# A change to a kernel

A Trainium2 kernel in raw Bass. Each change is traced through the code before it is run; then its result is given, and at the end why.

## The inputs

The reference program's inputs, by name, type and shape:

~~~text
x: float32 [4096, 128]
adj: float32 [4096, 4096]
L0_gnn_W1: float32 [128, 16]
L0_gnn_W2: float32 [16, 128, 128]
L0_gnn_b: float32 [16, 128]
L0_ffn_W_fx: float32 [512, 128]
L0_ffn_b_fx: float32 [512]
L0_ffn_W_x: float32 [512, 128]
L0_ffn_b_x: float32 [512]
L0_ffn_W_slice: float32 [64, 64]
L0_ffn_b_slice: float32 [64]
L0_ffn_temperature: float32 [1, 8, 1, 1]
L0_ffn_hy_in_w: float32 [1168, 512]
L0_ffn_hy_conv_w: float32 [640, 3]
L0_ffn_hy_conv_b: float32 [640]
L0_ffn_hy_dt_bias: float32 [8]
L0_ffn_hy_A_log: float32 [8]
L0_ffn_hy_D: float32 [8]
L0_ffn_hy_fcD_w: float32 [8, 512]
L0_ffn_hy_norm_w: float32 [512]
L0_ffn_hy_out_w: float32 [512, 512]
L0_ffn_out_w: float32 [128, 512]
L0_ffn_out_b: float32 [128]
L1_gnn_x2: float32 [4096, 128]
L1_gnn_eps1: float32 [1]
L1_gnn_eps2: float32 [1]
L1_gnn_W1: float32 [3, 128, 128]
L1_gnn_b1: float32 [3, 128]
L1_gnn_W2: float32 [3, 128, 128]
L1_gnn_b2: float32 [3, 128]
L1_gnn_Wm: float32 [128, 256]
L1_gnn_bm: float32 [128]
L1_ffn_Wr: float32 [128, 8]
L1_ffn_br: float32 [8]
L1_ffn_ln_g: float32 [8, 128]
L1_ffn_ln_b: float32 [8, 128]
L1_ffn_W1: float32 [8, 128, 512]
L1_ffn_b1: float32 [8, 512]
L1_ffn_W2: float32 [8, 512, 128]
L1_ffn_b2: float32 [8, 128]
~~~

## The kernel

This version passes the check below. Parts that the changes do not touch are left out, as marked.

~~~python
import concourse.bass as bass
from concourse import mybir
from contextlib import ExitStack
F32 = mybir.dt.float32
F32R = mybir.dt.float32r
I32 = mybir.dt.int32
ALU = mybir.AluOpType
ACT = mybir.ActivationFunctionType
AX = mybir.AxisListType.X
P = 128
N = 4096
D = 128
BW = 512
NB = N // BW
NT = N // P
TB = BW // P
UJ = 2
NU = NT // UJ
UW = UJ * BW
RING = 4
LEAD = 3
KG = 16
HEADS, HP, G = 8, 64, 64
HG = HEADS * G
HB = HG // P
DI = HEADS * HP
NIN = 2 * DI + 2 * 64 + 2 * HEADS
E = 8
HID = 512
HC = HID // P
STEPS = E * HC
VBANKS = ((3, 4), (1, 7))
PE_TAIL = {0: "layer 0, first", 1: "layer 0, second", 2: "layer 1, first", 3: "layer 1, second", 4: "layer 2, first",
           5: "layer 2, second", 7: "merge", 9: "turn", 19: "turn back", 21: "route", 28: "turn weights"}
ACT_TAIL = {1: "layer 0, first", 2: "layer 0, second", 3: "layer 1, first", 4: "layer 1, second", 5: "layer 2, first",
            6: "layer 2, second", 20: "keep normed", 23: "exponentials", 30: "store weights"}
DVE_TAIL = {8: "merge", 10: "statistics", 12: "root", 14: "second variance", 15: "second root", 17: "norm", 22: "route",
            25: "choose", 29: "keep weights"}
TW = D + 1
EPS = 1e-5
CW = P + 8 * 64 + 64 + P + 64
def build_network(nc, A, out_t, scratch_xn, scratch_w):
    ctx = ExitStack()
    with ctx:
        sems = {}
        def sem(name):
            if name not in sems:
                sems[name] = ctx.enter_context(nc.semaphore(name))
            return sems[name]
        T = {}
        def overlay(nbytes, *groups):
            for group in groups:
                with ExitStack() as st:
                    for name, shape, dt in group:
                        T[name] = st.enter_context(nc.sbuf_tensor("t_" + name, shape, dt))
            ctx.enter_context(nc.sbuf_tensor(f"region_{groups[0][0][0]}", [P, nbytes // 4], F32))
# ... lines 57 to 93 left out
        for name, shape in [("ident", [P, P]), ("stat", [P, TB, 6]), ("mv", [P, TB, 2]), ("ve", [P, TB]),
# ... lines 95 to 97 left out
            T[name] = ctx.enter_context(nc.sbuf_tensor("t_" + name, shape, F32))
# ... lines 99 to 110 left out
        ps = ctx.enter_context(nc.psum_tensor("ps", [P, 8, 512], F32))
        at = [0]
        def hs(n):
            at[0] += n
            return hsc[:, at[0] - n:at[0]]
# ... lines 116 to 140 left out
        XB, XNB = (g1, m1raw), (g2, m2raw)
# ... lines 142 to 144 left out
        MIXER = ["den", "rden", "norm", "slices_ps", "slices", "st_ps", "st", "in_ps", "pad", "tap0", "tap1", "tap2",
# ... lines 146 to 149 left out
        def mixer_after(eng, step):
            eng.wait_ge(sem("mixer"), MIXER.index(step) + 1)
        def mixer_done(ins):
            ins.then_inc(sem("mixer"), 1)
        block = ctx.enter_context(nc.Block())
        def lo_sem(u):
            return sem("rest_pool") if u % 4 == 3 else sem("rest_dve")
        def lo_val(blk, u):
            return 4 * blk + u // 4 + 1 if u % 4 == 3 else 12 * blk + 3 * (u // 4) + u % 4 + 1
        def before(blk, u, n):
            return (blk, u - n) if u >= n else (None if isinstance(blk, int) and blk == 0 else (blk - 1, u - n + NU))
        def after(blk, u, n):
            return (blk, u + n) if u + n < NU else (blk + 1, u + n - NU)
        def split_act(act, blk, u):
            s = u % RING
            act.wait_ge(sem(f"raw_in{s}"), 16 * (4 * blk + u // 4 + 1))
            prev = before(blk, u, RING)
            if prev:
                act.wait_ge(sem("unit_used"), NU * prev[0] + prev[1] + 1)
            nc.scalar.activation(ah[:, s, :], raw[:, s, :], ACT.Copy).then_inc(sem("rounded"), 1)
        def split_rest(eng, which, blk, u):
            if (u % 4 == 3) != (which is nc.gpsimd):
                return
            s = u % RING
            eng.wait_ge(sem("rounded"), NU * blk + u + 1)
            which.tensor_tensor(al[:, s, :], raw[:, s, :], ah[:, s, :].bitcast(F32), ALU.subtract).then_inc(lo_sem(u), 1)
        def load_unit(sp, blk, ib, u):
            s = u % RING
            prev = before(blk, u, RING)
            if prev:
                sp.wait_ge(lo_sem(prev[1]), lo_val(*prev))
            sp.dma_start(raw[:, s, :], A["adjt"][ib, u]).then_inc(sem(f"raw_in{s}"), 16)
        def mm3(o, wh, wl, mh, ml, start, stop):
            nc.tensor.matmul(o, wh, mh, start=start, stop=False)
            nc.tensor.matmul(o, wh, ml, start=False, stop=False)
            return nc.tensor.matmul(o, wl, mh, start=False, stop=stop)
        def transposes(src, bank, name):
            for q in range(TB):
                last = nc.tensor.transpose(ps[:, bank, q * P:(q + 1) * P], src[:, q * P:(q + 1) * P], ident[:])
            last.then_inc(sem(name), 1)
        def own(ins, tag):
            return ins.then_inc(sem(tag + "_own"), 1)
        def own_step(dve, k, tag, per, n):
            dve.wait_ge(sem(tag + "_own"), per * k + n)
        def ln_stats(dve, k, src, tag, per=5):
            for q in range(TB):
                last = nc.vector.bn_stats(stat[:, q, :], src(q))
            own(last, tag)
            own_step(dve, k, tag, per, 1)
            nc.vector.memset(pause[:], 0.0)
            for q in range(TB):
                last = nc.vector.bn_aggr(mv[:, q, :], stat[:, q, :])
            own(last, tag)
            own_step(dve, k, tag, per, 2)
            nc.vector.tensor_scalar(ve[:], mv[:, :, 1], EPS, None, ALU.add).then_inc(sem(tag + "_ve"), 1)
        def ln_guess(act, k, tag, v, first):
            act.wait_ge(sem(tag + "_ve"), k + 1)
            nc.scalar.activation(lnv[:], v, ACT.Ln).then_inc(sem(tag + "_ln"), 1)
            act.wait_ge(sem(tag + "_ln"), k + 1)
            nc.scalar.activation(first, lnv[:], ACT.Exp, scale=-0.5).then_inc(sem(tag + "_guess"), 1)
        def ln_newton(dve, k, tag, v, first, t1, t2, root, own_tag=None, per=5, n=3):
            o = own_tag or tag
            dve.wait_ge(sem(tag + "_guess"), k + 1)
            own(nc.vector.scalar_tensor_tensor(t1, first, -0.5, first, ALU.mult, ALU.mult), o)
            own_step(dve, k, o, per, n)
            own(nc.vector.tensor_tensor(t2, t1, v, ALU.mult), o)
            own_step(dve, k, o, per, n + 1)
            own(nc.vector.scalar_tensor_tensor(root, t2, 1.5, first, ALU.add, ALU.mult), o)
            own_step(dve, k, o, per, n + 2)
        def ln_apply(src, dst, root, name):
            for q in range(TB):
                last = nc.vector.tensor_scalar(dst(q), src(q), mv[:, q, 0:1], root[:, q:q + 1], ALU.subtract, ALU.mult)
            last.then_inc(sem(name), 1)
        @block.sync
        def _(sp):
            def load(dst, src, name):
                sp.dma_start(dst, src).then_inc(sem(name), 16)
            nodes = A["x"].rearrange("(t p) d -> p t d", p=P)
            load(x_n[:, 0:TB], nodes[:, 0:TB], "x_in0")
            load(ident[:], A["cst"][:, 0:P], "ident_in")
            load(w2raw[:], A["w2"], "w2_in")
            load(w1t[:], A["w1t"], "prep_in")
            load(gb[:], A["gb"], "prep_in")
            load(wx[:], A["wx"].rearrange("(b p) d -> p b d", p=P), "prep_in")
            load(wslt[:], A["wslt"], "prep_in")
            load(bxc[:], A["bx"], "prep_in")
            load(bsl[:], A["bslice"].partition_broadcast(P), "prep_in")
            load(tempb[:], A["temp"].partition_broadcast(P), "prep_in")
            load(x_n[:, TB:], nodes[:, TB:], "x_in")
            load(res[:], A["xt"], "xt_in")
            small = [(outb[:], A["outb"].rearrange("(p o) -> p o", o=1)), (bmc[:], A["bm"].rearrange("(p o) -> p o", o=1)),
                     (gbias[:, 0:3], A["gb1"]), (gbias[:, 3:6], A["gb2"]),
                     (epsb[:, 0:1], A["eps1"].partition_broadcast(P)), (epsb[:, 1:2], A["eps2"].partition_broadcast(P)),
                     (lngb[:, 0, :], A["lng"]), (lngb[:, 1, :], A["lnb"]),
                     (b1c[:], A["b1"]), (wr[:], A["wr"]), (brb[:], A["br"].partition_broadcast(P)),
                     (low[:], A["cst"][:, CW - 64:CW]), (b2c[:], A["b2"])]
            for dst, src in small:
                load(dst, src, "small_in")
            sp.wait_ge(sem("prep_done"), 1)
            sp.wait_ge(sem("w2_split"), 1)
            for u in range(NU):
                load_unit(sp, 0, 0, u)
            with sp.Fori(1, NB) as ib:
                for u in range(NU):
                    load_unit(sp, ib, ib, u)
            sp.wait_ge(sem("unit_used"), NU * NB)
            for dst, src in [(wfxt[:], A["wfxt"]), (bfx[:], A["bfx"].rearrange("(o n) -> o n", o=1)),
# ... lines 257 to 265 left out
                             (x2raw[:], A["x2"].rearrange("(t p) d -> p t d", p=P))]:
                load(dst, src, "mixer_in")
            mixer_after(sp, "msl")
            def second(blk, ib, begin=0):
                for u in range(begin, NU):
                    load_unit(sp, blk, ib, u)
                    if u == 5:
                        if not isinstance(ib, int) or ib > 0:
                            sp.wait_ge(sem("m1_rest"), ib)
                            sp.wait_ge(sem("m2_rest"), ib)
                            sp.wait_ge(sem("b1_used"), ib)
                        load(m1raw[:], A["m1"][ib], "m_in")
                        load(m2raw[:], A["m2"][ib], "m_in")
            for u in range(RING):
                load_unit(sp, NB, 0, u)
            sp.wait_ge(sem("out_ps"), NB)
            load(mlp[:], A["mlpw"], "mlp_in")
            sp.wait_ge(sem("xn_rest"), NB)
            sp.wait_ge(sem("res2_ok"), NB)
            second(NB, 0, RING)
            with sp.Fori(1, NB) as ib:
                second(ib + NB, ib)
            def load_block(b):
                if not isinstance(b, int) or b > 0:
                    sp.wait_ge(sem("wb_in"), 16 * b)
                    sp.wait_ge(sem("mx_rest"), b)
                sp.wait_ge(sem("xn_stored"), 16 * (b + 1))
                sp.wait_ge(sem("w_stored"), 16 * (b + 1))
                if not isinstance(b, int) or b > 1:
                    sp.wait_ge(sem("weighted"), E * (b - 1))
                load(xnr[:], scratch_xn[:, bass.ts(b, BW)], "xnr_in")
                load(wb[:, b % 2, :, :], scratch_w[:, bass.ts(b, BW)].partition_broadcast(P), "wb_in")
            def store_block(b):
                sp.wait_ge(sem("added"), (E - 1) * (b + 1))
                sp.dma_start(out_t[:, bass.ts(b, BW)], total[:]).then_inc(sem("out_done"), 16)
# ... lines 301 to 303 left out
            store_block(0)
            with sp.Fori(2, NB) as b:
                load_block(b)
                store_block(b - 1)
            store_block(NB - 1)
            sp.wait_ge(sem("out_done"), 16 * NB)
        @block.tensor
        def _(pe):
            def fold():
                pe.wait_ge(sem("bias_cols"), 1)
                for h in range(HEADS):
                    o, b = HP * (h % 2), h // 2
                    nc.tensor.matmul(ps[:, VBANKS[0][h % 2], b * G:(b + 1) * G], wx[o:o + HP, b, :], wslt[o:o + HP, :],
                                     start=True, stop=True)
                for h in range(HEADS):
                    o, b = HP * (h % 2), h // 2
                    last = nc.tensor.matmul(ps[:, VBANKS[1][h % 2], b * G:(b + 1) * G], bxb[o:o + HP, b, :],
                                            wslt[o:o + HP, :], start=True, stop=True)
                last.then_inc(sem("fold_ps"), 1)
            def h_transposes(b):
                pe.wait_ge(sem("la_xn"), b + 1)
                if not isinstance(b, int) or b > 0:
                    pe.wait_ge(sem("node_ok"), b)
                transposes(h_n[:].rearrange("p a d -> p (a d)"), 0, "h_ps")
            def h_products(b, par, has_next):
                pe.wait_ge(sem("ht_rest"), b + 1)
                if not isinstance(b, int) or b > 0:
                    pe.wait_ge(sem("term_ok"), b)
                for q in range(TB):
                    hh, hl = hth[:, par, q * P:(q + 1) * P], htl[:, par, q * P:(q + 1) * P]
                    c = KG * D
                    last = mm3(ps[:, 0, q * KG:(q + 1) * KG], hh, hl, w2h[:, c:c + KG], w2l[:, c:c + KG], True, True)
                last.then_inc(sem("node_ps"), 1)
                mm3(ps[:, 2, :], wbh[:], wbl[:], hth[:, par, :], htl[:, par, :], True, True).then_inc(sem("term_ps"), 1)
                if isinstance(b, int) and b == 0:
                    pe.wait_ge(sem("prep_done"), 1)
                for q in range(TB):
                    hh, hl = hth[:, par, q * P:(q + 1) * P], htl[:, par, q * P:(q + 1) * P]
                    if not isinstance(b, int) or b > 0 or q > 1:
                        pe.wait_ge(sem("acc_ok"), TB * b + q - 1)
                    for kc in (0, 1):
                        last = mm3(ps[:, VBANKS[q % 2][kc], :], hh, hl, w2h[:, kc * 512:(kc + 1) * 512],
                                   w2l[:, kc * 512:(kc + 1) * 512], True, True)
                    last.then_inc(sem("hw_dve"), 1)
                    if q == 2 and has_next:
                        h_transposes(b + 1)
                    for kc in (2, 3):
                        if not isinstance(b, int) or b > 0 or q > 0:
                            pe.wait_ge(sem("prod_half" if kc == 2 else "prod_ok"), TB * b + q)
                        mm3(ps[:, 3 + kc, :], hh, hl, w2h[:, kc * 512:(kc + 1) * 512],
                            w2l[:, kc * 512:(kc + 1) * 512], True, True).then_inc(sem("hw_act"), 1)
            pe.wait_ge(sem("ident_in"), 16)
            h_transposes(0)
            pe.wait_ge(sem("prep_in"), 16 * 7)
            nc.tensor.matmul(ps[:, 5, 0:P], w1t[:], gb[:], start=True, stop=True).then_inc(sem("wb_ps"), 1)
            fold()
            pe.wait_ge(sem("w2_split"), 1)
            pe.wait_ge(sem("wb_rest"), 1)
            h_products(0, 0, True)
            with pe.Fori(0, NB // 2 - 1) as i:
                h_products(2 * i + 1, 1, True)
                h_products(2 * i + 2, 0, True)
# ... lines 366 to 473 left out
            def deslice(b, par):
                if not isinstance(b, int) or b >= 2:
                    pe.wait_ge(sem("x2_ok"), b - 1)
                for hb in range(HB):
                    last = nc.tensor.matmul(ps[:, par, :], msl[:, hb * D:(hb + 1) * D], sw_t[:, hb, bass.ts(b, BW)],
                                            start=(hb == 0), stop=(hb == HB - 1))
                last.then_inc(sem("out_ps"), 1)
            def x2_transposes(b, par, has_next2):
                pe.wait_ge(sem("x2_ok"), b + 1)
                if not isinstance(b, int) or b >= 2:
                    pe.wait_ge(sem("lc_xn"), b - 1)
                for q in range(TB):
                    last = nc.tensor.transpose(ps[:, 2 + par, q * P:(q + 1) * P], XB[par][:, q * P:(q + 1) * P], ident[:])
                last.then_inc(sem("x2n_ps"), 1)
                if has_next2:
                    deslice(b + 2, par)
# ... lines 490 to 498 left out
            def post2(slot, b):
# ... lines 500 to 519 left out
                if slot == 11:
                    pe.wait_ge(sem("x3t_ok"), b + 1)
                    pe.wait_ge(sem("b1_used"), min(b + 2, NB) if isinstance(b, int) else b + 2)
                    for q in range(TB):
                        last = nc.tensor.matmul(ps[:, 6, q * E:(q + 1) * E], g2[:, q * P:(q + 1) * P], wr[:], start=True, stop=True)
# ... lines 525 to 530 left out
            def expert_bias(e):
                pe.wait_ge(sem("m_in"), 32 * (e + 1))
                for hc in range(HC):
                    last = nc.tensor.matmul(ps[:, 6, 64 + hc:65 + hc], m1raw[:, hc * P:(hc + 1) * P],
                                            lngb[:, 1, bass.ts(e, 1)], start=True, stop=True)
                last.then_inc(sem("b1_ps"), 1)
# ... lines 537 to 591 left out
            def up(b, k):
                e, hc = divmod(k, HC)
                if k >= 4 or not isinstance(b, int) or b > 0:
                    pe.wait_ge(sem("gelu_ok"), STEPS * b + k - 3)
                if k == 0:
                    pe.wait_ge(sem("mx_rest"), b + 1)
                cols = bass.ts(b, BW)
                w = slice(hc * P, (hc + 1) * P)
                mm3(ps[:, k % 4, :], m1h[:, e, w], m1l[:, e, w], mxh[:, cols], mxl[:, cols], True, True)\
                    .then_inc(sem("up_ps"), 1)
            def down(b, k):
                e, hc = divmod(k, HC)
                pe.wait_ge(sem("gelu_rest"), STEPS * b + k + 1)
                if hc == 0 and (not isinstance(b, int) or b > 0 or e >= 2):
                    pe.wait_ge(sem("weighted"), E * b + e - 1)
                mm3(ps[:, 4 + e % 2, :], m2h[:, e, hc, :], m2l[:, e, hc, :], geh[:, k % 4, :], gelo[:, k % 4, :],
                    hc == 0, hc == HC - 1).then_inc(sem("down_used"), 1)
            def experts(b, last_block, parts={}):
                for k in range(STEPS):
                    if k + 3 < STEPS:
                        up(b, k + 3)
                    elif not last_block:
                        up(b + 1, k + 3 - STEPS)
                    if k in parts:
                        tail(parts[k])
                    down(b, k)
# ... lines 618 to 624 left out
            experts(0, False, PE_TAIL)
            with pe.Fori(1, NB - 1) as b:
                experts(b, False)
            experts(NB - 1, True)
        @block.scalar
        def _(act):
            nc.scalar.preload_act_table_set("natural_log_exp_and_others")
            ln_guess(act, 0, "la", ve[:], r0[:])
            act.wait_ge(sem("la_shift"), 1)
            for q in range(TB):
                last = nc.scalar.activation(h_n[:, q, :], x_n[:, q, :], ACT.Identity, bias=nmr[:, q:q + 1], scale=rs[:, q:q + 1])
            last.then_inc(sem("la_xn"), 1)
            act.wait_ge(sem("w2_in"), 16)
            nc.scalar.activation(w2h[:], w2raw[:], ACT.Copy).then_inc(sem("w2_round"), 1)
            act.wait_ge(sem("wb_ok"), 1)
            nc.scalar.activation(wbh[:], wbf[:], ACT.Copy).then_inc(sem("wb_round"), 1)
            def h_norm(b):
                act.wait_ge(sem("la_shift"), b + 1)
                if not isinstance(b, int) or b > 0:
                    act.wait_ge(sem("h_ps"), b)
                for q in range(TB):
                    last = nc.scalar.activation(h_n[:, q, :], x_n[:, TB * b + q, :], ACT.Identity, bias=nmr[:, q:q + 1],
                                                scale=rs[:, q:q + 1])
                last.then_inc(sem("la_xn"), 1)
            def h_round(b, par):
                act.wait_ge(sem("h_ps"), b + 1)
                nc.scalar.activation(hth[:, par, :], ps[:, 0, :], ACT.Copy).then_inc(sem("ht_round"), 1)
            def x0_round(t, s):
                act.wait_ge(sem("x0_full"), t + 1)
                nc.scalar.activation(x0h[:, t, :], x0f[:, s, :], ACT.Copy).then_inc(sem("x0_round"), 1)
            def basis(b, par, has_next):
                act.wait_ge(sem("node_ps"), b + 1)
                nc.scalar.activation(node[:, par].rearrange("p q k -> p (q k)"), ps[:, 0, 0:TB * KG], ACT.Copy)\
                    .then_inc(sem("node_ok"), 1)
                act.wait_ge(sem("node_ok"), b + 1)
                for q in range(TB):
                    act.wait_ge(sem("hw_act"), 2 * (TB * b + q) + 1)
                    if not isinstance(b, int) or b > 0 or q >= 2:
                        act.wait_ge(sem("tree1"), TB * b + q - 1)
                    for i in range(8):
                        k = 8 + i
                        if i == 4:
                            if q == 0 and has_next:
                                ln_guess(act, b + 1, "la", ve[:], r0[:])
                            act.wait_ge(sem("hw_act"), 2 * (TB * b + q) + 2)
                        last = nc.scalar.activation(prod[:, q % 2, i, :], ps[:, 5 + i // 4, (i % 4) * D:(i % 4 + 1) * D],
                                                    ACT.Copy, scale=node[:, par, q, k:k + 1])
                        if i % 4 == 3:
                            last.then_inc(sem("prod_ok" if i == 7 else "prod_half"), 1)
                    if not isinstance(b, int) or b > 0 or q >= 2:
                        x0_round(TB * b + q - 2, (q - 2) % TB)
                    if q == 0:
                        act.wait_ge(sem("term_ps"), b + 1)
                        nc.scalar.activation(term_t[:, bass.ts(b, BW)], ps[:, 2, :], ACT.Copy).then_inc(sem("term_ok"), 1)
                        if has_next:
                            h_norm(b + 1)
                    if q == 1 and has_next:
                        h_round(b + 1, 1 - par)
            h_round(0, 0)
            basis(0, 0, True)
            with act.Fori(0, NB // 2 - 1) as i:
                basis(2 * i + 1, 1, True)
                basis(2 * i + 2, 0, True)
            basis(NB - 1, 1, False)
            for u in range(LEAD - 1):
                split_act(act, 0, u)
            x0_round(NT - 2, 2)
            x0_round(NT - 1, 3)
            def post1(slot, b):
                if slot == 1:
                    act.wait_ge(sem("x1_ok"), b + 1)
                    nc.scalar.activation(res[:, bass.ts(b, BW)], xn_t[:], ACT.Copy).then_inc(sem("res1_ok"), 1)
                if slot == 1:
                    ln_guess(act, b, "lb", ve[:], r0[:])
                if slot == 4:
                    act.wait_ge(sem("xnt_ps"), b + 1)
# ... lines 701 to 711 left out
            def pass1(ib, first, last):
                for u in range(NU):
                    nxt = after(ib, u, LEAD)
                    if u + LEAD < NU or not last:
                        split_act(act, *nxt)
                    if not first:
                        post1(u, ib - 1)
            split_act(act, 0, LEAD - 1)
            pass1(0, True, False)
            with act.Fori(1, NB - 1) as ib:
                pass1(ib, False, False)
            pass1(NB - 1, False, True)
# ... lines 724 to 798 left out
            def pass2(blk, ib, first, last):
                for u in range(NU):
                    nxt = after(blk, u, LEAD)
                    if u + LEAD < NU or not last:
                        split_act(act, *nxt)
                    if not first:
                        post2(u, ib - 1)
                    if u == 8:
                        act.wait_ge(sem("m_in"), 32 * (ib + 1))
                        nc.scalar.activation(m2h[:, ib, :, :], m2raw[:].rearrange("p (c d) -> p c d", c=HC), ACT.Copy)\
                            .then_inc(sem("m2_round"), 1)
# ... lines 810 to 818 left out
            def tail(part):
                b, bank = NB - 1, ps[:, 7, :]
                if part.startswith("layer"):
                    i, second = int(part[6]), part.endswith("second")
                    act.wait_ge(sem("mlp_ps"), 6 * b + 2 * i + 1 + second)
                    nc.scalar.activation((g2 if second else g1)[:], bank, ACT.Relu, bias=gbias[:, 3 * second + i:3 * second + i + 1])\
                        .then_inc(sem("g_out" if i == 2 else "g_ok"), 1)
                if part == "keep normed":
                    post2(10, b)
# ... lines 828 to 831 left out
            def mx_round(b):
                act.wait_ge(sem("xnr_in"), 16 * (b + 1))
                nc.scalar.activation(mxh[:, bass.ts(b, BW)], xnr[:], ACT.Copy).then_inc(sem("mx_round"), 1)
            def gelu(b, k):
                act.wait_ge(sem("up_ps"), STEPS * b + k + 1)
                if k >= 4 or not isinstance(b, int) or b > 0:
                    act.wait_ge(sem("gelu_rest"), STEPS * b + k - 3)
                nc.scalar.activation(gel[:, k % 4, :], ps[:, k % 4, :], ACT.Gelu, bias=b1c[:, k:k + 1]).then_inc(sem("gelu_ok"), 1)
            def gelu_round(k):
                act.wait_ge(sem("gelu_ok"), k + 1)
                if k >= 4:
                    act.wait_ge(sem("down_used"), k - 3)
                nc.scalar.activation(geh[:, k % 4, :], gel[:, k % 4, :], ACT.Copy).then_inc(sem("gelu_round_act"), 1)
            def experts(b, last_block, parts={}):
                for k in range(STEPS):
                    if k + 2 < STEPS:
                        gelu(b, k + 2)
                        if parts and k % 2 == 1:
                            gelu_round(k + 2)
                    elif not last_block:
                        gelu(b + 1, k + 2 - STEPS)
                    if k in parts:
                        tail(parts[k])
                    if k == 16 and not last_block:
                        mx_round(b + 1)
            act.wait_ge(sem("unit_used"), 2 * NU * NB)
# ... lines 858 to 862 left out
            experts(0, False, ACT_TAIL)
            with act.Fori(1, NB - 1) as b:
                experts(b, False)
            experts(NB - 1, True)
        @block.vector
        def _(dve):
            nc.vector.memset(sums[:], 0.0).then_inc(sem("sums_ok0"), 1)
            nc.vector.memset(xn_n[:, :, D:TW], 1.0).then_inc(sem("ones_ok"), 1)
            def la_norm(b, part):
                if part == 0:
                    ln_stats(dve, b, lambda q: x_n[:, b * TB + q, :], "la")
                else:
                    ln_newton(dve, b, "la", ve[:], r0[:], r1[:], r2[:], rs[:])
                    nc.vector.scalar_tensor_tensor(nmr[:], mv[:, :, 0], -1.0, rs[:], ALU.mult, ALU.mult).then_inc(sem("la_shift"), 1)
            dve.wait_ge(sem("x_in0"), 16)
            la_norm(0, 0)
            la_norm(0, 1)
            dve.wait_ge(sem("prep_in"), 16 * 7)
            nc.vector.tensor_copy(bxb[:], bxc[:].unsqueeze(2).to_broadcast([P, HB, P])).then_inc(sem("bias_cols"), 1)
            nc.vector.tensor_scalar(itemp[:], tempb[:], 1e-6, None, ALU.max).then_inc(sem("temp_max"), 1)
            dve.wait_ge(sem("temp_max"), 1)
            nc.vector.reciprocal(itemp[:], itemp[:]).then_inc(sem("itemp"), 1)
            dve.wait_ge(sem("itemp"), 1)
            dve.wait_ge(sem("w2_round"), 1)
            nc.vector.tensor_tensor(w2l[:], w2raw[:], w2h[:].bitcast(F32), ALU.subtract).then_inc(sem("w2_split"), 1)
            dve.wait_ge(sem("wb_ps"), 1)
            nc.vector.tensor_copy(wbf[:], ps[:, 5, 0:P]).then_inc(sem("wb_ok"), 1)
            dve.wait_ge(sem("wb_round"), 1)
            nc.vector.tensor_tensor(wbl[:], wbf[:], wbh[:].bitcast(F32), ALU.subtract).then_inc(sem("wb_rest"), 1)
            def heads(ap):
                return ap.rearrange("p (h g) -> p h g", h=HEADS)
            def fold():
                dve.wait_ge(sem("fold_ps"), 1)
                for r in range(2):
                    def every2(ap):
                        return ap.rearrange("p (i r g) -> p i r g", r=2, g=G)[:, :, r, :]
                    def bank(pair):
                        return ps[:, pair[r], 0:4 * G].rearrange("p (i g) -> p i g", g=G)
                    nc.vector.tensor_tensor(every2(wc[:]), bank(VBANKS[0]), itemp[:, r::2].unsqueeze(2).to_broadcast([P, 4, G]), ALU.mult)
                    nc.vector.tensor_tensor(every2(cb[:]), bank(VBANKS[1]), bsl[:].unsqueeze(1).to_broadcast([P, 4, G]),
                                            ALU.add).then_inc(sem("cb_sum"), 1)
                dve.wait_ge(sem("cb_sum"), 2)
                nc.vector.tensor_tensor(heads(cb[:]), heads(cb[:]), itemp[:].unsqueeze(2).to_broadcast([P, HEADS, G]), ALU.mult)\
                    .then_inc(sem("prep_done"), 1)
            def h_rest(b, par):
                dve.wait_ge(sem("ht_round"), b + 1)
                nc.vector.tensor_tensor(htl[:, par, :], ps[:, 0, :], hth[:, par, :].bitcast(F32), ALU.subtract)\
                    .then_inc(sem("ht_rest"), 1)
            def x0_full(t, s):
                dve.wait_ge(sem("acc_sum"), t + 1)
                dve.wait_ge(sem("tree3"), t + 1)
                if not isinstance(t, int) or t > 3:
                    dve.wait_ge(sem("x0_rest"), t - 3)
                nc.vector.tensor_tensor(x0f[:, s, :], acc[:, s % 2, 0, :], part[:, s % 2, 0, :], ALU.add).then_inc(sem("x0_full"), 1)
            def x0_rest(t, s):
                dve.wait_ge(sem("x0_round"), t + 1)
                nc.vector.tensor_tensor(x0l[:, t, :], x0f[:, s, :], x0h[:, t, :].bitcast(F32), ALU.subtract).then_inc(sem("x0_rest"), 1)
            def basis(b, par, has_next, has_next2):
                dve.wait_ge(sem("node_ok"), b + 1)
                for q in range(TB):
                    t = TB * b + q
                    if not isinstance(b, int) or b > 0 or q > 1:
                        dve.wait_ge(sem("x0_full"), t - 1)
                    dve.wait_ge(sem("hw_dve"), t + 1)
                    for i in range(4):
                        for c in range(2):
                            k, src, a = 4 * c + i, ps[:, VBANKS[q % 2][c], i * D:(i + 1) * D], acc[:, q % 2, c, :]
                            if i == 0:
                                ins = nc.vector.tensor_scalar(a, src, node[:, par, q, k:k + 1], None, ALU.mult)
                            else:
                                dve.wait_ge(sem(f"chain{c}"), 3 * t + i)
                                ins = nc.vector.scalar_tensor_tensor(a, src, node[:, par, q, k:k + 1], a, ALU.mult, ALU.add)
                            if i < 3:
                                ins.then_inc(sem(f"chain{c}"), 1)
                    ins.then_inc(sem("acc_ok"), 1)
                    if q == 2 and has_next:
                        h_rest(b + 1, 1 - par)
                    if not isinstance(b, int) or b > 0 or q > 2:
                        x0_rest(t - 3, (q - 3) % TB)
                    if not isinstance(b, int) or b > 0 or q > 0:
                        x0_full(t - 1, (q - 1) % TB)
                    if q == 0 and has_next:
                        la_norm(b + 1, 1)
                    if q == 3 and has_next2:
                        la_norm(b + 2, 0)
            h_rest(0, 0)
            fold()
            dve.wait_ge(sem("x_in"), 16)
            la_norm(1, 0)
            basis(0, 0, True, True)
            with dve.Fori(0, NB // 2 - 2) as i:
                basis(2 * i + 1, 1, True, True)
                basis(2 * i + 2, 0, True, True)
            basis(NB - 3, 1, True, True)
            basis(NB - 2, 0, True, False)
            basis(NB - 1, 1, False, False)
            for u in range(LEAD - 1):
                split_rest(dve, nc.vector, 0, u)
# ... lines 961 to 963 left out
            def hg(ap):
                return ap.rearrange("p (h g) -> p h g", h=HEADS)
            def post1(slot, b):
# ... lines 967 to 975 left out
                if slot == 2:
                    ln_newton(dve, b, "lb", ve[:], r0[:], r1[:], r2[:], rs[:])
                    ln_apply(lambda q: ps[:, 2, q * P:(q + 1) * P], lambda q: xn_n[:, q, 0:D], rs, "lb_xn")
                if 5 <= slot < 9:
# ... lines 980 to 996 left out
            def pass1(ib, first, last):
                for u in range(NU):
                    nxt = after(ib, u, LEAD)
                    if u in (0, 2) and not first:
                        post1(u, ib - 1)
                    if u + LEAD < NU or not last:
                        split_rest(dve, nc.vector, *nxt)
                    if u not in (0, 2) and not first:
                        post1(u, ib - 1)
# ... lines 1006 to 1117 left out
            def x2_block(b, par):
                dve.wait_ge(sem("out_ps"), b + 1)
                if not isinstance(b, int) or b >= 2:
                    dve.wait_ge(sem("x2n_ps"), b - 1)
                    dve.wait_ge(sem("res2_ok"), b - 1)
                nc.vector.scalar_tensor_tensor(XB[par][:], ps[:, par, :], outb[:], res[:, bass.ts(b, BW)], ALU.add, ALU.add)\
                    .then_inc(sem("x2_ok"), 1)
            def xn_rest(b, par):
                dve.wait_ge(sem("xn_round"), b + 1)
                nc.vector.tensor_tensor(xnl[:, bass.ts(b, TB), :], XNB[par][:].rearrange("p (t d) -> p t d", t=TB),
                                        xnh[:, bass.ts(b, TB), :].bitcast(F32), ALU.subtract).then_inc(sem("xn_rest"), 1)
            def x2_norm(b, par, has_next):
                if has_next:
                    x2_block(b + 1, 1 - par)
                dve.wait_ge(sem("x2n_ps"), b + 1)
                ln_stats(dve, b, lambda q: ps[:, 2 + par, q * P:(q + 1) * P], "lc")
                if not isinstance(b, int) or b > 0:
                    xn_rest(b - 1, 1 - par)
                ln_newton(dve, b, "lc", ve[:], r0[:], r1[:], r2[:], rs[:])
                nc.vector.scalar_tensor_tensor(r3[:], mv[:, :, 0], -1.0, rs[:], ALU.mult, ALU.mult).then_inc(sem("lc_shift"), 1)
# ... lines 1138 to 1149 left out
            def e4(ap):
                return ap.rearrange("p q e -> p (q e)")
# ... lines 1152 to 1213 left out
            def expert_weights(e):
# ... lines 1215 to 1221 left out
                nc.vector.tensor_tensor(m2l[:, e, :, :], m2raw[:].rearrange("p (c d) -> p c d", c=HC),
                                        m2h[:, e, :, :].bitcast(F32), ALU.subtract).then_inc(sem("m2_rest"), 1)
                dve.wait_ge(sem("b1_ps"), e + 1)
                nc.vector.tensor_tensor(b1c[:, bass.ts(e, HC)], ps[:, 6, 64:64 + HC], b1c[:, bass.ts(e, HC)], ALU.add)\
                    .then_inc(sem("b1_used"), 1)
            def pass2(blk, ib, first, last):
                for u in range(NU):
                    nxt = after(blk, u, LEAD)
                    early = u in (5, 7, 8)
                    if early and not first:
                        post2(u, ib - 1)
                    if u + LEAD < NU or not last:
                        split_rest(dve, nc.vector, *nxt)
                    if not early and not first:
                        post2(u, ib - 1)
                    if u == 10:
                        expert_weights(ib)
# ... lines 1239 to 1244 left out
            def step(ins, count):
                ins.then_inc(sem("tail_own"), 1)
                dve.wait_ge(sem("tail_own"), count)
            def root_newton(v, out, t1, t2, count):
                step(nc.vector.tensor_scalar(out.bitcast(I32), v.bitcast(I32), 1, None, ALU.logical_shift_right), count + 1)
                step(nc.vector.tensor_scalar(out.bitcast(I32), out.bitcast(I32), -1, 0x5f3759df, ALU.mult, ALU.add), count + 2)
                for i in range(3):
                    c = count + 3 + 3 * i
                    step(nc.vector.scalar_tensor_tensor(t1, out, -0.5, out, ALU.mult, ALU.mult), c)
                    step(nc.vector.tensor_tensor(t2, t1, v, ALU.mult), c + 1)
                    step(nc.vector.scalar_tensor_tensor(out, t2, 1.5, out, ALU.add, ALU.mult), c + 2)
# ... lines 1256 to 1282 left out
            def split(b, k):
                dve.wait_ge(sem("gelu_ok"), STEPS * b + k + 1)
                if k >= 4 or not isinstance(b, int) or b > 0:
                    dve.wait_ge(sem("down_used"), STEPS * b + k - 3)
                if isinstance(b, int) and b == 0 and k % 2 == 1:
                    dve.wait_ge(sem("gelu_round_act"), k // 2 + 1)
                else:
                    nc.vector.tensor_copy(geh[:, k % 4, :], gel[:, k % 4, :]).then_inc(sem("gelu_round"), 1)
                    dve.wait_ge(sem("gelu_round"), STEPS * b + k + 1 - STEPS // 2 if not (isinstance(b, int) and b == 0) else k // 2 + 1)
                nc.vector.tensor_tensor(gelo[:, k % 4, :], gel[:, k % 4, :], geh[:, k % 4, :].bitcast(F32), ALU.subtract)\
                    .then_inc(sem("gelu_rest"), 1)
# ... lines 1294 to 1308 left out
            def mx_rest(b):
                dve.wait_ge(sem("mx_round"), b + 1)
                nc.vector.tensor_tensor(mxl[:, bass.ts(b, BW)], xnr[:], mxh[:, bass.ts(b, BW)].bitcast(F32), ALU.subtract)\
                    .then_inc(sem("mx_rest"), 1)
            def experts(b, last_block, parts={}):
                for k in range(STEPS):
                    if k + 2 < STEPS:
                        split(b, k + 2)
                    elif not last_block:
                        split(b + 1, k + 2 - STEPS)
                    if k in parts:
                        tail(parts[k])
                    if k % HC == HC - 1:
                        weigh(b, k // HC)
                    if k == 17 and not last_block:
                        mx_rest(b + 1)
# ... lines 1325 to 1334 left out
        def _(pool):
            def tree(b):
                for q in range(TB):
                    t, s = TB * b + q, q % 2
                    pool.wait_ge(sem("prod_ok"), t + 1)
                    if not isinstance(b, int) or b > 0 or q > 1:
                        pool.wait_ge(sem("x0_full"), t - 1)
                    nc.gpsimd.tensor_tensor(part[:, s], prod[:, s, 0:4, :], prod[:, s, 4:8, :], ALU.add).then_inc(sem("tree1"), 1)
                    pool.wait_ge(sem("tree1"), t + 1)
                    nc.gpsimd.tensor_tensor(part[:, s, 0:2, :], part[:, s, 0:2, :], part[:, s, 2:4, :], ALU.add).then_inc(sem("tree2"), 1)
                    pool.wait_ge(sem("acc_ok"), t + 1)
                    nc.gpsimd.tensor_tensor(acc[:, s, 0, :], acc[:, s, 0, :], acc[:, s, 1, :], ALU.add).then_inc(sem("acc_sum"), 1)
                    pool.wait_ge(sem("tree2"), t + 1)
# ... lines 1348 to 1351 left out
            def post1(slot, b):
                if 6 <= slot < 10:
                    q = slot - 6
                    pool.wait_ge(sem("lg_max"), TB * b + q + 1)
                    nc.gpsimd.tensor_tensor(hg(lg[:, q, :]), hg(lg[:, q, :]), smx[:, q, :].unsqueeze(2).to_broadcast([P, HEADS, G]),
                                            ALU.subtract).then_inc(sem("lg_sub"), 1)
                if 9 <= slot < 13:
                    q = slot - 9
                    pool.wait_ge(sem("lg_rec"), TB * b + q + 1)
                    nc.gpsimd.tensor_tensor(hg(lg[:, q, :]), hg(lg[:, q, :]), sden[:, q, :].unsqueeze(2).to_broadcast([P, HEADS, G]),
                                            ALU.mult).then_inc(sem("sw_ok"), 1)
            def hg(ap):
                return ap.rearrange("p (h g) -> p h g", h=HEADS)
            def pass1(ib, first, last):
                for u in range(NU):
                    nxt = after(ib, u, LEAD)
                    if u + LEAD < NU or not last:
                        split_rest(pool, nc.gpsimd, *nxt)
                    if not first:
                        post1(u, ib - 1)
# ... lines 1372 to 1377 left out
            pool.wait_ge(sem("x2_round"), 1)
            nc.gpsimd.tensor_tensor(x2l[:], x2raw[:], x2h[:].bitcast(F32), ALU.subtract).then_inc(sem("x2_rest"), 1)
            def keep(b, par):
                pool.wait_ge(sem("x2_ok"), b + 1)
                nc.gpsimd.tensor_copy(res[:, bass.ts(b, BW)], XB[par][:]).then_inc(sem("res2_ok"), 1)
# ... lines 1383 to 1385 left out
            def post2(slot, b):
                if slot == 6:
                    pool.wait_ge(sem("x3_ok"), b + 1)
                    nc.gpsimd.tensor_copy(res[:, bass.ts(b, BW)], g2[:]).then_inc(sem("res3_ok"), 1)
            def pass2(blk, ib, first, last):
                for u in range(NU):
                    nxt = after(blk, u, LEAD)
                    if u + LEAD < NU or not last:
                        split_rest(pool, nc.gpsimd, *nxt)
                    if not first:
                        post2(u, ib - 1)
# ... lines 1397 to 1400 left out
            def add(b):
                for e in range(1, E):
                    if isinstance(b, int) and b == 0 and e == 2:
                        post2(6, NB - 1)
                    pool.wait_ge(sem("weighted"), E * b + e + 1)
                    if e > 1:
                        pool.wait_ge(sem("added"), (E - 1) * b + e - 1)
                    elif not isinstance(b, int) or b > 0:
                        pool.wait_ge(sem("out_done"), 16 * b)
                    nc.gpsimd.tensor_tensor(total[:], wy[:, 0, :] if e == 1 else total[:], wy[:, e % 2, :], ALU.add)\
                        .then_inc(sem("added"), 1)
# ... lines 1412 to 1414 left out
def kernel(**inputs):
# ... lines 1416 to 1432 left out
    low = np.tile(np.tril(np.ones((E, E), np.float32), -1).reshape(1, 64), (P, 1))
    cst = np.concatenate([np.eye(P, dtype=np.float32), np.tile(own, (1, HEADS)), first_off, side, low], 1)
# ... lines 1435 to 1457 left out
    ins = {k: nc.dram_tensor("in_" + k, a.shape, F32, kind="ExternalInput").ap() for k, a in arrays.items()}
    out_t = nc.dram_tensor("out_t", (D, N), F32, kind="ExternalOutput").ap()
    scratch_xn = nc.dram_tensor("scratch_xn", (D, N), F32).ap()
    scratch_w = nc.dram_tensor("scratch_w", (E, N), F32).ap()
# ... lines 1462 to 1465 left out
~~~

## The check

Each version is built for the chip and then run in the instruction-level simulator with its race detector on. The run must end, and the outputs must be finite and agree with the reference within bounds. A version can fail by a data race, a semaphore race, a deadlock, NaN or inf, wrong values, a read of memory that it has not written, or a refusal by the build. The simulator fills memory that was never written with NaN and refuses most reads of bytes that still belong to an earlier tile.

## Change 1, to the kernel above

~~~diff
--- before.py
+++ after.py
@@ -339,19 +339,26 @@
                     pe.wait_ge(sem("prep_done"), 1)
                 for q in range(TB):
                     hh, hl = hth[:, par, q * P:(q + 1) * P], htl[:, par, q * P:(q + 1) * P]
-                    if not isinstance(b, int) or b > 0 or q > 1:
-                        pe.wait_ge(sem("acc_ok"), TB * b + q - 1)
-                    for kc in (0, 1):
-                        last = mm3(ps[:, VBANKS[q % 2][kc], :], hh, hl, w2h[:, kc * 512:(kc + 1) * 512],
-                                   w2l[:, kc * 512:(kc + 1) * 512], True, True)
-                    last.then_inc(sem("hw_dve"), 1)
+                    def vector_pair():
+                        if not isinstance(b, int) or b > 0 or q > 1:
+                            pe.wait_ge(sem("acc_ok"), TB * b + q - 1)
+                        for kc in (0, 1):
+                            last = mm3(ps[:, VBANKS[q % 2][kc], :], hh, hl, w2h[:, kc * 512:(kc + 1) * 512],
+                                       w2l[:, kc * 512:(kc + 1) * 512], True, True)
+                        last.then_inc(sem("hw_dve"), 1)
+                    def scalar_pair():
+                        for kc in (2, 3):
+                            if not isinstance(b, int) or b > 0 or q > 0:
+                                pe.wait_ge(sem("prod_half" if kc == 2 else "prod_ok"), TB * b + q)
+                            mm3(ps[:, 3 + kc, :], hh, hl, w2h[:, kc * 512:(kc + 1) * 512],
+                                w2l[:, kc * 512:(kc + 1) * 512], True, True).then_inc(sem("hw_act"), 1)
+                    if q == 0:
+                        scalar_pair()
+                    vector_pair()
                     if q == 2 and has_next:
                         h_transposes(b + 1)
-                    for kc in (2, 3):
-                        if not isinstance(b, int) or b > 0 or q > 0:
-                            pe.wait_ge(sem("prod_half" if kc == 2 else "prod_ok"), TB * b + q)
-                        mm3(ps[:, 3 + kc, :], hh, hl, w2h[:, kc * 512:(kc + 1) * 512],
-                            w2l[:, kc * 512:(kc + 1) * 512], True, True).then_inc(sem("hw_act"), 1)
+                    if q > 0:
+                        scalar_pair()
             pe.wait_ge(sem("ident_in"), 16)
             h_transposes(0)
             pe.wait_ge(sem("prep_in"), 16 * 7)
@@ -652,7 +659,7 @@
             def x0_round(t, s):
                 act.wait_ge(sem("x0_full"), t + 1)
                 nc.scalar.activation(x0h[:, t, :], x0f[:, s, :], ACT.Copy).then_inc(sem("x0_round"), 1)
-            def basis(b, par, has_next):
+            def basis(b, par, has_next, has_next2):
                 act.wait_ge(sem("node_ps"), b + 1)
                 nc.scalar.activation(node[:, par].rearrange("p q k -> p (q k)"), ps[:, 0, 0:TB * KG], ACT.Copy)\
                     .then_inc(sem("node_ok"), 1)
@@ -664,8 +671,6 @@
                     for i in range(8):
                         k = 8 + i
                         if i == 4:
-                            if q == 0 and has_next:
-                                ln_guess(act, b + 1, "la", ve[:], r0[:])
                             act.wait_ge(sem("hw_act"), 2 * (TB * b + q) + 2)
                         last = nc.scalar.activation(prod[:, q % 2, i, :], ps[:, 5 + i // 4, (i % 4) * D:(i % 4 + 1) * D],
                                                     ACT.Copy, scale=node[:, par, q, k:k + 1])
@@ -681,11 +686,14 @@
                     if q == 1 and has_next:
                         h_round(b + 1, 1 - par)
             h_round(0, 0)
-            basis(0, 0, True)
-            with act.Fori(0, NB // 2 - 1) as i:
-                basis(2 * i + 1, 1, True)
-                basis(2 * i + 2, 0, True)
-            basis(NB - 1, 1, False)
+            ln_guess(act, 1, "la", ve[:], r0[:])
+            basis(0, 0, True, True)
+            with act.Fori(0, NB // 2 - 2) as i:
+                basis(2 * i + 1, 1, True, True)
+                basis(2 * i + 2, 0, True, True)
+            basis(NB - 3, 1, True, True)
+            basis(NB - 2, 0, True, False)
+            basis(NB - 1, 1, False, False)
             for u in range(LEAD - 1):
                 split_act(act, 0, u)
             x0_round(NT - 2, 2)
@@ -918,6 +926,8 @@
                 dve.wait_ge(sem("x0_round"), t + 1)
                 nc.vector.tensor_tensor(x0l[:, t, :], x0f[:, s, :], x0h[:, t, :].bitcast(F32), ALU.subtract).then_inc(sem("x0_rest"), 1)
             def basis(b, par, has_next, has_next2):
+                if has_next:
+                    la_norm(b + 1, 1)
                 dve.wait_ge(sem("node_ok"), b + 1)
                 for q in range(TB):
                     t = TB * b + q
@@ -941,9 +951,7 @@
                         x0_rest(t - 3, (q - 3) % TB)
                     if not isinstance(b, int) or b > 0 or q > 0:
                         x0_full(t - 1, (q - 1) % TB)
-                    if q == 0 and has_next:
-                        la_norm(b + 1, 1)
-                    if q == 3 and has_next2:
+                    if q == 1 and has_next2:
                         la_norm(b + 2, 0)
             h_rest(0, 0)
             fold()
~~~

### Trace

1. The hunks, in order.
- Hunk 1 (PE, `h_products`): two local functions, `vector_pair` and `scalar_pair`. At q = 0 the scalar pair (kc 2, 3; banks 5 and 6; `hw_act`) is issued before the vector pair (VBANKS; `hw_dve`). For q > 0 the old order stays.
- Hunk 2 (Act): `basis` gains the parameter `has_next2`.
- Hunk 3 (Act): `ln_guess(act, b + 1, "la", ve[:], r0[:])` leaves the i == 4 place. It touches `ve`, `lnv`, `r0`, `la_ve`, `la_ln`, `la_guess`.
- Hunk 4 (Act): `ln_guess(act, 1, ...)` is added after `h_round(0, 0)`. The loop shrinks to NB // 2 - 2 trips, with three peeled calls.
- Hunk 5 (DVE): `la_norm(b + 1, 1)` now opens `basis(b)`. It touches `rs`, `nmr`, `r1`, `r2`, `la_own`, `la_shift`.
- Hunk 6 (DVE): the old q == 0 call goes, and `la_norm(b + 2, 0)` moves from q == 3 to q == 1. It touches `stat`, `mv`, `ve`, `la_ve`.

2. Hunk 1, first block. Does the scalar pair at b = 0 overwrite a bank still in use? Bank 5 held the `w1t` product, read by `nc.vector.tensor_copy(wbf[:], ps[:, 5, 0:P])`. PE has passed `pe.wait_ge(sem("wb_rest"), 1)`, which follows that copy through `wb_ok` and `wb_round`. No printed earlier use of bank 6 exists. The vector pair's banks 3, 4 and 1, 7 carried the fold, and `prep_done` is still waited before the q loop. Closed.

3. Hunk 1, later blocks. At b = 1, q = 0 the scalar pair waits `prod_half` >= 4 and `prod_ok` >= 4. These are Act's products for tile 3, in block 0. Could that wait block the vector pair in a cycle? Act's tile 3 needs `hw_act` 7 and 8, which PE issued at q = 3 of block 0, and `tree1` >= 2. The printed part of tree for tile 1 waits `prod_ok` 2, and no `x0_full` because q = 1 there. Nothing in that chain needs block 1's vector pair. Some lines of tree are left out, after `tree2`. `hw_act` still rises in the order of tiles, so Act's counts 2t + 1 and 2t + 2 keep their meaning. The inner functions run at once within the same q, so they see the right q, `hh` and `hl`. Closed.

4. Hunks 5 and 6, buffers. Does `la_norm(b + 1, 1)` overwrite `rs` or `nmr` while Act's `h_norm(b)` still reads them? For b = 1, `h_norm(1)` increments `la_xn` to 2, PE's `h_transposes(1)` waits for that and gives `h_ps` 2, Act's `h_round(1)` gives `ht_round` 2, and DVE's `h_rest(1)` in `basis(0)` at q = 2 waits for that. The new write comes afterwards in `basis(1)`. At b = 0 the same chain ends in `h_rest(0, 0)`, which stands before `basis(0)`. Closed.

5. Do `la_own` counts still match? Stats for block k give 5k + 1 and 5k + 2, and the Newton steps 5k + 3 to 5k + 5. The DVE order is stats 1 (6, 7), Newton 1 (8, 9, 10), stats 2 (11, 12) at q == 1. That agrees. `ve` of block 2 is written after DVE has waited `la_guess` >= 2, hence after Act's Ln of block 1 read the old `ve`: `lnv` comes before the Exp that increments. Closed.

6. Startup with hunk 4. Act runs `h_round(0, 0)`, then `ln_guess(act, 1, ...)`, which waits `la_ve` >= 2. DVE passes `h_rest(0, 0)` on `ht_round` 1, then `fold()` on `fold_ps` (issued by PE before `h_products`), then `x_in`, then `la_norm(1, 0)`, which makes `la_ve` 2. Act then makes `la_guess` 2. DVE's `la_norm(1, 1)` at the head of `basis(0)` waits `la_guess` >= 2 and passes, giving `la_shift` 2. Act's `basis(0)` finds `node_ps` 1 and later calls `h_norm(1)` on `la_shift` 2. No hang in this part.

7. Who now issues the guess for block 2? DVE's `basis(0)` at q == 1 calls `la_norm(2, 0)`, so `la_ve` becomes 3. `basis(1)` opens with `la_norm(2, 1)`, whose `ln_newton` runs `dve.wait_ge(sem(tag + "_guess"), k + 1)` with k = 2, so `la_guess` >= 3 is required.

The increments of `la_guess` come only from `ln_guess` with tag "la". Act's code has `ln_guess(act, 0, "la", ...)` at its head and the new `ln_guess(act, 1, "la", ...)`. The call in `basis` is removed. The new parameter `has_next2` is named in the signature and in the calls, but no line in the body uses it. Act's `basis` is printed without a gap. Could an addition lie between the hunks? The header offsets are +7 at 652 to 659 and 664 to 671, then +5 at 681 to 686, which is exactly 7 minus the two removed lines. Nothing is hidden there. The pass-1 call uses "lb", which is another semaphore.

8. Follow it. `la_guess` stays at 2 for ever. DVE gets through `basis(0)`: `h_rest(1)` at q == 2 needs `ht_round` 2, reached through PE's `h_transposes(1)` and Act's `h_round(1)` at q == 1. DVE then enters the loop with i = 0 and stops in `basis(1)` at its first wait, `la_guess` >= 3.

Act enters its own loop at `basis(1)`. It gets `node_ps` 2, since PE had `ht_rest` 2. At q = 0 it reaches `h_norm(2)`, which waits `la_shift` >= 3. That increment comes only from DVE's `la_norm(2, 1)`, behind the stopped wait. PE then waits on `acc_ok` and the products, and Pool on products or `acc_ok`. Sync waits on `unit_used` at the latest. No engine can raise `la_guess`.

9. Could something else fail earlier? Up to this point the moved accesses are ordered by steps 2 to 5. The operands of the moved instructions keep their shapes, engines and memories, and the guess keeps its `la_ln` wait between Ln and Exp. The Act loop of two trips covers blocks 1 to 4, followed by 5, 6 and 7, matching DVE. Nothing here gives a build refusal.

10. Forecast: the hoisted statistics and Newton steps are sound, but the guess for blocks 2 to 7 was removed from Act and not put back. On every schedule DVE waits for `la_guess` 3 at the start of `basis(1)`, while Act waits for `la_shift` 3. The run hangs.

Verdict before the run: it deadlocks (chance of passing: 2 in 100).

### Result

The version deadlocked.

~~~text
DeadlockException: Deadlock detected!
simulate(): machine quiescent with 20 timeline(s) still parked — deadlock:
  The program has branches, so an instruction said to be still to come may never run.
  Core 0: DVE is stuck at I-5079 (TensorScalarPtr, kernel.py:213): la_guess (Sem187) is 2 and must be >= 3. Everything found on this core that adds to it has run; ACT I-3104 (Activation, ker
~~~

## Trying a fix

Step 7 found it: the message's DVE wait, `la_guess` is 2 and must be >= 3, is the newton wait for block 2. The ACT part is cut. Act must supply guess b + 2 after the statistics at q == 1, for which q == 2 with `has_next2` serves.

~~~diff
--- before.py
+++ after.py
@@ -672,4 +672,6 @@
                         k = 8 + i
                         if i == 4:
+                            if q == 2 and has_next2:
+                                ln_guess(act, b + 2, "la", ve[:], r0[:])
                             act.wait_ge(sem("hw_act"), 2 * (TB * b + q) + 2)
                         last = nc.scalar.activation(prod[:, q % 2, i, :], ps[:, 5 + i // 4, (i % 4) * D:(i % 4 + 1) * D],
~~~

Blocks 0 to 5 now issue guesses 2 to 7, so `la_guess` reaches 8. The new wait, `la_ve` >= b + 3, needs only products of tiles up to q == 1, already issued by Act. `r0` is overwritten after DVE's Newton steps for b + 1, which precede those statistics. The remaining risk is a fault in the moved order or in left-out lines that the early hang hid; it looks small. Chance of passing: 90 in 100.

The patched version passed the check.

The pass bears out that restoring the producer removes the hang; it was not run on a chip. The patch cures the fault, and the hoisted statistics and Newton steps stay. It gives up some freedom: the second four products of tile q == 2 in Act now stand behind the wait for `la_ve`. By the same order, the end of the same q, after `x0_round`, should serve too; that was not run. The word "only" in the try was too narrow: the statistics at q == 1 also stand behind Act's `node_ok`, its guess for block b + 1 and, from block 1 on, `x0_round` of the third tile of the block before. Act issues all of these earlier as well, so the placement holds. The moves of the change were tested only together.

## Why change 1 failed

The deciding rule comes from the code and the message: a wait needs enough increments. In the kernel before the change, the in-block call `ln_guess(act, b + 1, "la", ve[:], r0[:])` supplied one for every block after the first. A chip would hang too (not run): the Trainium skill's page on debugging hangs lists unsatisfiable semaphore waits as a cause.

The trace in hindsight. The forecast was right. Step 7 decided it, and its header offsets, +7 and then +5, recount correctly. Step 8 named the same wait as the message. The results settle the stop at `la_guess`, and the patched version passed with the other hunks in place; the later stalls of PE, Pool and Sync in step 8 are not shown in the printed part of the message. By the code, step 8 was inexact about PE: in block 1 the products of tile 4 are done before Act reaches `h_norm(2)`, so PE stops at q == 2 on `acc_ok` >= 5 alone. Step 3 rested partly on the left-out lines of tree.

To carry over. When a producer call is moved or removed, count the increments still made over all blocks against the consumer's largest wait, and see that the increments each wait needs can run without passing that wait. A newly added parameter that the body never uses is a hint that a call is missing.
